# A change to a kernel

A Trainium2 kernel in raw Bass. Each change is traced through the code before it is run; then its result is given, and at the end why.

## The inputs

From the reference program:

~~~python
kernel_name = 'mk_flamingo_gated_d1_seqx_r2_c97a7b'
~~~

The reference program's inputs, by name, type and shape:

~~~text
x: float32 [8, 224, 512]
ctx_1024: float32 [8, 750, 512]
mask_Bx1xSxS2_ik0: int32 [8, 1, 224, 750]
g_xattn: float32 [1]
g_ffn: float32 [1]
L0_xattn_W_q: float32 [512, 512]
L0_xattn_W_k: float32 [512, 512]
L0_xattn_W_v: float32 [512, 512]
L0_xattn_W_o: float32 [512, 512]
L0_ffn_gate_w: float32 [8, 512]
L0_ffn_w_gate: float32 [8, 2048, 512]
L0_ffn_w_up: float32 [8, 2048, 512]
L0_ffn_w_down: float32 [8, 512, 2048]
~~~

## The kernel

This version passes the check below. Parts that the changes do not touch are left out, as marked.

~~~python
from contextlib import ExitStack
import concourse.bass as bass
from concourse import mybir
F32 = mybir.dt.float32
F32R = mybir.dt.float32r
BF16 = mybir.dt.bfloat16
I32 = mybir.dt.int32
U32 = mybir.dt.uint32
ALU = mybir.AluOpType
ACT = mybir.ActivationFunctionType
AX_X = mybir.AxisListType.X
ds = bass.ds
B, S, D = 8, 224, 512
S2 = 750
H, DK = 16, 32
E, I = 8, 2048
TOPK = S // E * 2
P = 128
DC = D // P
QP, QC = 112, S // 112
KP, KC = 125, S2 // 125
KN = 376
SK = 2 * KN
HG, NG = 4, H // 4
# ... lines 25 to 40 left out
C_COS = C_ID + P
C_SIN = C_COS + S
# ... lines 43 to 50 left out
def after(eng, sem, value):
    if not (isinstance(value, int) and value <= 0):
        eng.wait_ge(sem, value)
def program(nc, ctxT, x, maskq, maskt, wk, wv, wq, wo, gatew, gx, gf, wstream, consts, rotations, out):
# ... lines 55 to 58 left out
    with ExitStack() as top:
        def sem(name):
            return top.enter_context(nc.semaphore(name))
        def sb(stack, name, shape, dt=F32):
            return stack.enter_context(nc.sbuf_tensor(name, shape, dt))
        def ps(stack, name, shape, dt=F32):
# ... lines 65 to 67 left out
        cos, sin = cst[:, C_COS:C_COS + S], cst[:, C_SIN:C_SIN + S]
# ... lines 69 to 76 left out
def project_context(nc, sem, sb, ps, ctxT, wk, wv, wq, wq_sb, wq_in, gx, gf, consts, rotations, kd, vd, cst, gains):
    with ExitStack() as st:
# ... lines 79 to 82 left out
        rot = sb(st, "rot", [P, 2, SK])
        cos, sin = rot[:, 0], rot[:, 1]
# ... lines 85 to 112 left out
        with nc.Block() as block:
            @block.sync
            def _(sp):
                def hold(s_, v_):
                    sp.wait_ge(s_, v_)
                    sp.nop(nofuse=True)
# ... lines 119 to 130 left out
                def pair(i, last):
# ... lines 132 to 151 left out
                for s in range(2):
                    sp.wait_ge(k_stored[s], 16 * B * NG // 2)
# ... lines 154 to 156 left out
            def _(pool):
                pool.dma_start(rot[:], rotations).then_inc(consts_in, 16)
# ... lines 159 to 163 left out
            def _(act):
                def high_w(k, c):
# ... lines 166 to 169 left out
                    nc.scalar.activation(w_hi[:, k, c], wraw[:, k, c], ACT.Copy).then_inc(wsplit_hi, 1)
                def high_ctx(i, j, c):
# ... lines 172 to 176 left out
                    nc.scalar.activation(c_hi[j][:, c, 0:S2], c_raw[j][:, c, :], ACT.Copy).then_inc(ctx_hi, 1)
                def high_k(i, j, g):
                    act.wait_ge(ksum_done, group(i, j, g) + 1)
                    after(act, k_stored[g % 2], 16 * turn(i, j, g))
                    nc.scalar.activation(k_split[g % 2][:, 0], k_cos[g % 2][:], ACT.Copy).then_inc(khi_done, 1)
                def copy_v(i, j, c):
# ... lines 183 to 185 left out
                    nc.scalar.activation(v_out[:, :, c], v_ps[(KC * j + c) % 4][0:KP, :].rearrange("p (a n) -> p a n", a=2),
                                         ACT.Copy).then_inc(v_copied, 1)
                def pair(i, last):
# ... lines 189 to 208 left out
            def _(dve):
# ... lines 210 to 220 left out
                def rotate(i, j, g, between):
                    n, s = group(i, j, g), g % 2
                    raw = k_ps[s][:, :, 0:KN]
                    def halves(t):
                        return t.rearrange("p (a n) -> p a n", a=2)
                    after(dve, klo_done[s], turn(i, j, g))
                    dve.wait_ge(k_made, n + 1)
                    dve.nop(nofuse=True)
                    nc.vector.stream_shuffle(halves(k_rot[s][:]), raw, ROTATE).then_inc(krot_done, 1)
                    nc.vector.tensor_tensor(halves(k_cos[s][:]), raw, halves(cos), ALU.mult).then_inc(k_free[s], 1)
                    dve.wait_ge(krot_done, n + 1)
                    nc.vector.tensor_tensor(k_rot[s][:], k_rot[s][:], sin, ALU.mult).then_inc(ksin_done, 1)
                    between()
                    dve.wait_ge(k_free[s], turn(i, j, g) + 1)
                    dve.wait_ge(ksin_done, n + 1)
                    nc.vector.tensor_tensor(k_cos[s][:], k_cos[s][:], k_rot[s][:], ALU.add).then_inc(ksum_done, 1)
                def pair(i, last):
# ... lines 238 to 255 left out
            def _(pe):
# ... lines 257 to 281 left out
                def pair(i, first):
# ... lines 283 to 298 left out
F_XT, F_Q, F_USES = 0, 2, 4
R_Y, R_XNT, R_LOGIT, R_USES = 0, 2, 4, 5
ROUNDS = TOPK // 8
MLEAD = HG + 1
# ... lines 303 to 308 left out
def attend(nc, sem, sb, ps, x, maskq, maskt, wq_sb, wq_in, wo, gatew, kd, vd, xn_rows, out, cst, ident,
           cos, sin, gains, gate_all, row_all):
    with ExitStack() as st:
# ... lines 312 to 315 left out
        qs = sb(st, "qs", [P, H, S], F32R)
        vs, ones = [sb(st, f"vs{j}", [KP, KC, VH * DK]) for j in range(2)], sb(st, "ones", [KP, DK])
        mq_raw, mt_raw = sb(st, "mq_raw", [QP, QC, S2], I32), sb(st, "mt_raw", [KP, KC, S], I32)
        mq = sb(st, "mq", [QP, QC, SK])
        mt = [sb(st, f"mt{j}", [KP, KC, S], BF16) for j in range(2)]
        x_t, x_res = sb(st, "x_t", [QP, QC, D]), sb(st, "x_res", [QP, QC, D])
        stats, mv, rstd = sb(st, "stats", [QP, QC, 6]), sb(st, "mv", [QP, 2, QC, 2]), sb(st, "rstd", [QP, 2, QC])
# ... lines 323 to 330 stand in the diff
        e_t = [sb(st, f"e_t{j}", [KP, KC // 2, PAIR]) for j in range(2 * HG)]
        c_vs, cx = sb(st, "c_vs", [P, 2, PAIR]), sb(st, "cx", [P, NG, S])
        x2 = x_res
        x2o, xn2 = sb(st, "x2o", [QP, QC, D]), sb(st, "xn2", [QP, QC, D])
        flag = sb(st, "flag", [QP, 4, QC])
        lg, ex = sb(st, "lg", [QP, QC, E]), sb(st, "ex", [QP, QC, E])
        aff = sb(st, "aff", [QP, QC, B, E])
        lmax, lsum = sb(st, "lmax", [QP, QC]), sb(st, "lsum", [QP, QC])
        aff8 = [sb(st, f"aff8_{j}", [BE, S]) for j in range(2)]
        top_v, top_i = sb(st, "top_v", [BE, TOPK]), sb(st, "top_i", [BE, TOPK], U32)
        m_ps = [ps(st, f"m_ps{j}", [P, 2, 512]) for j in range(2)]
        s_ps = [ps(st, f"s_ps{j}", [P, 512]) for j in range(2)]
        o_ps, w_ps = ps(st, "o_ps", [P, 512]), ps(st, "w_ps", [P, 512])
        att_in, sel_set, fill_set = sem("att_in"), sem("sel_set"), sem("fill_set")
        x_in, mq_in, mt_in, xres_in = sem("x_in"), sem("mq_in"), sem("mt_in"), sem("xres_in")
# ... lines 346 to 348 left out
        qs_in = [sem(f"qs_in{j}") for j in range(NG)]
        ahead_step, rest_step, flag_step = sem("ahead_step"), sem("rest_step"), sem("flag_step")
        soft_step = sem("soft_step")
        mv_done = [sem(f"mv_done{j}") for j in range(2)]
        var_done, rstd_done = sem("var_done"), [sem(f"rstd_done{j}") for j in range(2)]
        xn_done, xn2_done = sem("xn_done"), sem("xn2_done")
# ... lines 355 to 361 stand in the diff
        pv_done, copied = sem("pv_done"), sem("copied")
        cx_done, recip_done, ones_set = sem("cx_done"), sem("recip_done"), sem("ones_set")
        lsub_done, lexp_done, aff_done = sem("lsub_done"), sem("lexp_done"), sem("aff_done")
        x2o_done, rows_stored, out_stored = sem("x2o_done"), sem("rows_stored"), sem("out_stored")
# ... lines 366 to 369 left out
        def exp_at(b, h, pc):
            if pc < 0:
                h, pc = h - 1, pc + KC // 2
            if h < 0:
                b, h = b - 1, h + H
# ... lines 375 to 384 left out
        with nc.Block() as block:
            @block.sync
            def _(sp):
                def hold(s_, v_):
                    if not (isinstance(v_, int) and v_ <= 0):
                        sp.wait_ge(s_, v_)
                        sp.nop(nofuse=True)
# ... lines 392 to 401 left out
                def load_x(b):
                    hold(xn_done, QC * b)
                    sp.dma_start(x_t[:], x[ds(b, 1)].rearrange("o p c n -> p (o c) n")).then_inc(x_in, 16)
# ... lines 405 to 407 left out
                def load_mt(b):
                    hold(mt_done, b)
                    sp.dma_start(mt_raw[:], maskt[ds(b, 1)].rearrange("o p c n -> p (o c) n")).then_inc(mt_in, 16)
# ... lines 411 to 413 left out
                def start():
# ... lines 415 to 418 left out
                    load_mt(0)
# ... lines 420 to 423 left out
                    load_x(1)
                def body(b, j, first, last):
                    for t in range(0, H, 2):
                        if t + 6 < H:
# ... lines 428 to 433 stand in the diff
                            load_v(b, 1)
                        if t == 4 and not last:
# ... lines 436 to 443 stand in the diff
                    load_res(B - 1)
                    sp.wait_ge(x_in, 16 * (B + 1))
                every_batch(sp, start, body, end)
            @block.gpsimd
            def _(pool):
                def hold(s_, v_):
                    if not (isinstance(v_, int) and v_ <= 0):
                        pool.wait_ge(s_, v_)
                        pool.nop(nofuse=True)
                def stack_q(b, g):
                    hold(qlo_done, b + 1)
                    hold(s_made, NST * (b - 1) + KC // 2 * (g * HG + HG))
                    for r, part in ((0, q_hi), (1, q_hi), (2, q_lo)):
                        pool.dma_start(qs[r * WAYS:r * WAYS + WAYS, g * HG:g * HG + HG, :].bitcast(F32),
                                     part[g * DK:g * DK + DK].bitcast(F32)).then_inc(qs_in[g], 16)
                def root(b, which, before):
                    hold(mv_done[which], b + 1)
# ... lines 461 to 466 stand in the diff
                def store_rows(b):
                    hold(xn2_done, QC * b + QC)
                    pool.dma_start(xn_rows.rearrange("(b c p) n -> b p c n", b=B, c=QC)[ds(b, 1)].rearrange("o p c n -> p (o c) n"),
                                   xn2[:]).then_inc(rows_stored, 16)
                def start():
                    nc.gpsimd.memset(minus_half[:], -0.5).then_inc(fill_set, 1)
                    nc.gpsimd.memset(mq[:, :, S2:SK], MASKED).then_inc(fill_set, 1)
                    nc.gpsimd.memset(mx[:], 0.0).then_inc(fill_set, 1)
# ... lines 475 to 505 stand in the diff
            @block.scalar
            def _(act):
                def copy_rows(n, free, sems):
                    for s_, v_ in sems:
                        after(act, s_, v_)
                    nc.scalar.activation(xT[:, n], w_ps[:, 0:2 * S], ACT.Copy).then_inc(free, 1)
                def x_columns(b, n):
# ... lines 513 to 523 stand in the diff
                def neg_max(b, g):
                    u = neg_use(g)
                    act.wait_ge(m_made, made(b, u))
                    nc.scalar.activation(qs[3 * WAYS:P, g * HG:g * HG + HG, :],
                                         m_ps[u % 2][3 * WAYS:P, 0:1, 0:S].broadcast_to((WAYS, HG, S)),
                                         ACT.Copy, scale=-1.0).then_inc(m_free[u % 2], 1)
                def exp(b, h, pc):
                    n = h * (KC // 2) + pc
                    act.wait_ge(s_made, NST * b + n + 1)
                    if h % HG == 0 and pc == 0:
                        after(act, pv_done, NG * b + h // HG - 1)
                    nc.scalar.activation(e_t[h % (2 * HG)][:, pc], s_ps[n % 2][0:KP, 0:PAIR], ACT.Exp, scale=SCALE).then_inc(exp_at(b, h, pc)[0], 1)
                def copy_ctx(b, q):
                    act.wait_ge(pv_done, NG * b + q + 1)
                    after(act, cx_done, NG * b + q - 1)
                    nc.scalar.activation(c_vs[:, q % 2], o_ps[:, 0:PAIR], ACT.Copy).then_inc(copied, 1)
# ... lines 540 to 542 left out
                def start():
                    for n in range(2):
                        x_columns(0, n)
# ... lines 546 to 555 stand in the diff
                    for t in range(H):
                        for pc in range(KC // 2):
                            exp(b, t, pc)
                            if pc == KC // 2 - 1 and t % HG == HG - 1:
                                if t < H - 1:
                                    neg_max(b, t // HG + 1)
                                elif not last:
                                    neg_max(b + 1, 0)
                            if pc == 0 and t % HG == 0:
                                if t >= 2 * HG:
# ... lines 566 to 582 stand in the diff
                        copy_ctx(B - 1, q)
                    for n in range(2):
                        x2_columns(B - 1, n)
# ... lines 586 to 588 left out
            def _(dve):
                def hold(s_, v_):
                    if not (isinstance(v_, int) and v_ <= 0):
                        dve.wait_ge(s_, v_)
                        dve.nop(nofuse=True)
# ... lines 594 to 598 left out
                def moments(b, which, src):
                    for c in range(QC):
                        ins = nc.vector.bn_stats(stats[:, c], src[:, c])
                    done(ins, ahead_step if which == 0 else rest_step, b + 1, alone=True)
                    for c in range(QC):
                        ins = nc.vector.bn_aggr(mv[:, which, c], stats[:, c])
                    ins.then_inc(mv_done[which], 1)
                def norm(b, which, src, dst, s_):
                    dve.wait_ge(rstd_done[which], b + 1)
                    dve.wait_ge(mv_done[which], b + 1)
                    for c in range(QC):
                        nc.vector.tensor_scalar(dst[:, c], src[:, c], mv[:, which, c, 0:1], rstd[:, which, c:c + 1],
                                                ALU.subtract, ALU.mult).then_inc(s_, 1)
                def mask_queries(b):
                    dve.wait_ge(mq_in, 16 * b + 16)
                    for qc in range(QC):
                        u = max_use(H - 1, qc)
                        after(dve, m_free[u % 2], freed(b - 1, u))
                    nc.vector.tensor_scalar(mq[:, :, 0:S2], mq_raw[:], 0, MASKED, ALU.is_equal, ALU.mult).then_inc(mq_done, 1)
                def mask_keys(b, j):
                    dve.wait_ge(mt_in, 16 * b + 16)
                    after(dve, *exp_at(b - 2, H - 1, KC // 2 - 1))
                    nc.vector.tensor_scalar(mt[j][:], mt_raw[:], 0, MASKED, ALU.is_equal, ALU.mult).then_inc(mt_done, 1)
                def maxima(b, h):
# ... lines 623 to 625 left out
                    if hh == 0:
                        g_, b_ = (g - 2, b) if g >= 2 else (g + 2, b - 1)
                        after(dve, m_made, made(b_, neg_use(g_)))
                    for qc in range(QC):
                        u = max_use(h, qc)
                        dve.wait_ge(m_made, made(b, u))
                        hold(m_free[u % 2], freed(b, u) - 1)
# ... lines 633 to 659 stand in the diff
                    done(nc.vector.tensor_scalar(flag[:, 0], mx[:, (NG - 1) % 2, :, 3 * WAYS], MASKED / 2, None, ALU.is_lt), flag_step, 5 * b + 1)
                    done(nc.vector.tensor_scalar(flag[:, 1], flag[:, 0], -1.0, 1.0, ALU.mult, ALU.add), flag_step, 5 * b + 2)
                    done(nc.vector.reciprocal(flag[:, 2], flag[:, 1]), flag_step, 5 * b + 3)
                    done(nc.vector.tensor_scalar(flag[:, 3], flag[:, 2], 0.0, None, ALU.mult), flag_step, 5 * b + 4)
                    done(nc.vector.tensor_scalar(flag[:, 1], flag[:, 0], -4.0, None, ALU.mult), flag_step, 5 * b + 5)
                def residual(b, c):
                    dve.wait_ge(xres_in, 16 * b + 16)
                    dve.wait_ge(rest_made, R_USES * b + R_Y + c + 1)
                    nc.vector.scalar_tensor_tensor(out=x2[:, c], in0=w_ps[0:QP, :], scalar=gains[0:QP, 0:1], in1=x_res[:, c],
                                                   op0=ALU.mult, op1=ALU.add).then_inc(rest_free, 1)
                def x2_out(b):
# ... lines 671 to 678 stand in the diff
                    dve.wait_ge(rest_made, R_USES * b + R_LOGIT + 1)
                    nc.vector.tensor_copy(lg[:], w_ps[0:QP, 0:QC * E].rearrange("p (c e) -> p c e", c=QC)).then_inc(rest_free, 1)
                    dve.wait_ge(rest_free, R_USES * b + R_LOGIT + 2)
                    done(nc.vector.tensor_reduce(lmax[:], lg[:], AX_X, ALU.max), soft_step, SOFT * b + 1)
                    nc.vector.tensor_tensor(lg[:], lg[:], lmax[:].rearrange("p (c o) -> p c o", o=1).broadcast_to((QP, QC, E)), ALU.subtract).then_inc(lsub_done, 1)
                def affinity(b):
                    dve.wait_ge(lexp_done, b + 1)
                    done(nc.vector.tensor_reduce(lsum[:], ex[:], AX_X, ALU.add), soft_step, SOFT * b + 2)
                    done(nc.vector.reciprocal(lsum[:], lsum[:]), soft_step, SOFT * b + 3)
                    done(nc.vector.tensor_tensor(ex[:], ex[:], lsum[:].rearrange("p (c o) -> p c o", o=1).broadcast_to((QP, QC, E)), ALU.mult), soft_step, SOFT * b + 4)
                    for c in range(QC):
                        nc.vector.tensor_scalar(aff[:, c, ds(b, 1), :].rearrange("p o e -> p (o e)"), ex[:, c], flag[:, 1, c:c + 1], None,
                                                ALU.add).then_inc(aff_done, 1)
                def rounds():
                    dve.wait_ge(rest_made, R_USES * B + 1)
                    nc.vector.tensor_copy(aff8[0][:], w_ps[0:BE, 0:S]).then_inc(rest_free, 1)
                    hold(rest_free, R_USES * B + 2)
# ... lines 696 to 700 left out
                    for k, col in enumerate((C_EVEN, C_ODD)):
                        half = cst[0:BE, col:col + 1]
                        nc.vector.tensor_scalar(gate_all[:, k], top_v[:], half, None, ALU.mult)
                        nc.vector.tensor_scalar(row_all[:, k], top_i[:], cst[0:BE, C_BASE:C_BASE + 1], half, ALU.add, ALU.mult)
                SOFT = 4
                def start():
                    nc.vector.memset(o_ps[:], 1.0).then_inc(sel_set, 1)
                    nc.vector.memset(flag[:], 0.0).then_inc(rest_free, 1)
                    dve.wait_ge(x_in, 16)
# ... lines 710 to 775 stand in the diff
                    affinity(b)
                    rounds()
                every_batch(dve, start, body, end)
            @block.tensor
            def _(pe):
                def take_slot(b, u):
                    after(pe, m_free[u % 2], freed(b, u) - 1)
                def turn(src, n, s_):
                    for c in range(2 * n, 2 * n + 2):
                        for qc in range(QC):
                            a = c % 2 * S + qc * QP
                            mm = nc.tensor.transpose(w_ps[:, a:a + QP], src[:, qc, c * P:c * P + P], ident[0:QP, 0:QP])
                    mm.then_inc(s_, 1)
                def turn_x(b, n):
                    if n == 0:
                        pe.wait_ge(rest_free, 1 if isinstance(b, int) and b < 2 else R_USES * (b - 2) + 1)
                    else:
                        pe.wait_ge(ahead_free, F_USES * b + F_XT + n)
                    pe.wait_ge(xn_done, QC * (b + 1))
                    turn(xn, n, ahead_made)
                def project_q(b, n):
                    pe.wait_ge(ahead_free, F_USES * b + F_Q + n)
                    for g in range(2 * n, 2 * n + 2):
                        for c in range(DC):
                            mm = nc.tensor.matmul(w_ps[:, g % 2 * S:g % 2 * S + S], wq_sb[:, c, g * P:g * P + P],
                                                  xT[:, c // 2, c % 2 * S:c % 2 * S + S], start=(c == 0), stop=(c == DC - 1))
                    mm.then_inc(ahead_made, 1)
                def project_out(b, qc, last):
                    if qc == 0:
                        pe.wait_ge(ahead_free, F_USES * (B if last else b + 3))
                    pe.wait_ge(rest_free, R_USES * b + R_Y + qc + 1)
                    pe.wait_ge(cx_done, NG * (b + 1))
                    for q in range(NG):
                        mm = nc.tensor.matmul(w_ps[0:QP, :], cx[:, q, qc * QP:qc * QP + QP], wo_sb[:, q, :],
                                              start=(q == 0), stop=(q == NG - 1))
                    mm.then_inc(rest_made, 1)
                def turn_x2(b, n):
                    pe.wait_ge(rest_free, R_USES * b + R_XNT + n + 1)
                    pe.wait_ge(xn2_done, QC * (b + 1))
                    turn(xn2, n, rest_made)
                def logits(b):
                    pe.wait_ge(rest_free, R_USES * b + R_LOGIT + 1)
                    for qc in range(QC):
                        for c in range(DC):
                            mm = nc.tensor.matmul(w_ps[0:QP, qc * E:qc * E + E],
                                                  xT[:, c // 2, c % 2 * S + qc * QP:c % 2 * S + qc * QP + QP],
                                                  gw_sb[:, c, :], start=(c == 0), stop=(c == DC - 1))
                    mm.then_inc(rest_made, 1)
                def turn_affinity():
                    pe.wait_ge(rest_free, R_USES * B + 1)
                    pe.wait_ge(aff_done, QC * B)
                    for qc in range(QC):
                        mm = nc.tensor.transpose(w_ps[0:BE, qc * QP:qc * QP + QP], aff[:, qc].rearrange("p b e -> p (b e)"), ident[0:QP, 0:QP])
                    mm.then_inc(rest_made, 1)
# ... lines 830 to 864 left out
                def values(b, q, part):
                    a, quad = q // 2, q % 2
                    if part == 0:
# ... lines 868 to 870 left out
                        for pc in range(1, KC // 2):
                            pe.wait_ge(*exp_at(b, HG * q + HG - 1, pc))
# ... lines 873 to 899 left out
                def body(b, j, first, last):
                    for t in range(H):
# ... lines 902 to 934 left out
                        else:
                            max_scores(0)
                            next_scores(0)
                            next_scores(1)
                            max_scores(1)
# ... lines 940 to 955 stand in the diff
                    for part in range(HG):
                        values(b, NG - 1, part)
                    for qc in range(QC):
                        project_out(b, qc, True)
                    for n in range(2):
                        turn_x2(b, n)
                    logits(b)
                    turn_affinity()
                every_batch(pe, start, body, end)
def experts(nc, sem, sb, ps, wstream, xn_rows, out_rows, cst, ident, gains, gate_all, row_all):
    with ExitStack() as st:
# ... lines 967 to 984 left out
        turned, gates_ready, idx_ready = sem("turned"), sem("gates_ready"), sem("idx_ready")
# ... lines 986 to 995 left out
        with nc.Block() as block:
            @block.sync
            def _(sp):
                def hold(s_, v_):
                    sp.wait_ge(s_, v_)
                    sp.nop(nofuse=True)
# ... lines 1002 to 1012 left out
            def _(pool):
                def hold(s_, v_):
                    if not (isinstance(v_, int) and v_ <= 0):
                        pool.wait_ge(s_, v_)
                        pool.nop(nofuse=True)
# ... lines 1018 to 1024 left out
                def scatter(e):
# ... lines 1026 to 1030 left out
                    for g in range(RG):
                        pool.indirect_dma_start(out_rows, bass.IndirectOffsetOnAxis(scatter_i[:, g:g + 1], 0), y_sb[:, g, :], None,
                                                compute_op=ALU.add).then_inc(scattered, 16)
# ... lines 1034 to 1043 left out
            def _(act):
                def split_w(e, u):
# ... lines 1046 to 1048 left out
                    nc.scalar.activation(w_hi[s][:], w_raw[s][:], ACT.Copy).then_inc(whi_done, 1)
                def split_x(e):
                    act.wait_ge(x_turned, e + 1)
                    for c in range(DC):
                        nc.scalar.activation(xs_hi[:, c], gu_ps[c][:, 0:SLOTS], ACT.Copy).then_inc(xhi_done, 1)
# ... lines 1054 to 1059 left out
                def expert(e, first, last):
                    for u in range(NU):
                        if not (last and u + LEAD >= NU):
                            split_w(*ahead(e, u))
                        if u < GU:
# ... lines 1065 to 1067 left out
                            nc.scalar.activation(h_hi[:, u], hid[u % 2][:], ACT.Copy).then_inc(hhi_done, 1)
# ... lines 1069 to 1075 left out
                    for d in range(DC // 2):
                        nc.scalar.activation(y_cols[:, d], y_ps[d][:, 0:SLOTS], ACT.Copy).then_inc(cols_act, 1)
# ... lines 1078 to 1087 left out
            def _(dve):
# ... lines 1089 to 1096 left out
                def scale_rows(e):
                    dve.wait_ge(y_turned, e + 1)
                    for g in range(RG // 2, RG):
                        nc.vector.tensor_scalar(y_sb[:, g], y_ps[g][0:RP, :], gate_t[:, ds(e, 1), g:g + 1].rearrange("p o g -> p (o g)"),
                                                None, ALU.mult).then_inc(y_dve, 1)
                def expert(e, first, last):
                    for u in range(NU):
                        if not (last and u + LEAD >= NU):
                            split_w(*ahead(e, u))
                        if u < GU:
                            dve.wait_ge(silu_done, GU * e + u + 1)
                            nc.vector.tensor_tensor(hid[u % 2][:], silu[u % 2][:], gu_ps[u % 2 * 2 + 1][:, 0:SLOTS],
                                                    ALU.mult).then_inc(hid_done[u % 2], 1)
# ... lines 1110 to 1120 left out
                dve.wait_ge(turned, 1)
                nc.vector.tensor_scalar(gate_t[:].rearrange("p e g -> p g e"), gu_ps[0][0:RP, 0:RG * E].rearrange("p (g e) -> p g e", g=RG),
                                        gains[0:RP, 1:2], None, ALU.mult).then_inc(gates_ready, 1)
# ... lines 1124 to 1135 left out
            def _(pe):
# ... lines 1137 to 1192 left out
                mm.then_inc(turned, 1)
# ... lines 1194 to 1250 left out
~~~

## The check

Each version is built for the chip and then run in the instruction-level simulator with its race detector on. The run must end, and the outputs must be finite and agree with the reference within bounds. A version can fail by a data race, a semaphore race, a deadlock, NaN or inf, wrong values, a read of memory that it has not written, or a refusal by the build. The simulator fills memory that was never written with NaN and refuses most reads of bytes that still belong to an earlier tile. The race detector takes semaphore waits and drains, with what follows from them, as order. Queue order serves between TensorE's matmuls and transposes, except in the row-tile case below; on another engine it does not order a compute instruction's write after an earlier compute instruction's read, whatever the distance. It also counts as data races, when nothing orders them, two engines on one PSUM bank and 32-partition quadrant, reads included; two matmuls from different row tiles of one tiling mode into one bank and quadrant; and two Pool instructions in which different Q7 cores both read or both write the same 16 partitions, the cores being counted from each operand's start partition. A wait on an engine's compute instruction covers its earlier compute instructions. Most reads of SBUF or PSUM bytes last written under another tensor's name are refused, padding included.

## Change 1, to the kernel above

~~~diff
--- before.py
+++ after.py
@@ -323,8 +323,7 @@
         var, minus_half = sb(st, "var", [QP, QC]), sb(st, "minus_half", [QP, QC])
         xn = sb(st, "xn", [QP, QC, D])
         xT = sb(st, "xT", [P, 2, 2 * S])
-        q_raw, q_rot = sb(st, "q_raw", [P, NG, S]), sb(st, "q_rot", [P, NG, S])
-        q_cos = sb(st, "q_cos", [P, NG, S])
+        q_rot, q_cos = sb(st, "q_rot", [P, NG, S]), sb(st, "q_cos", [P, NG, S])
         q_hi, q_lo = sb(st, "q_hi", [P, NG, S], F32R), sb(st, "q_lo", [P, NG, S], F32R)
         junk = [sb(st, f"junk{j}", [QP, SK]) for j in range(2)]
         mx = sb(st, "mx", [QP, 2, QC, P])
@@ -355,7 +354,7 @@
         m_made, m_free = sem("m_made"), [sem(f"m_free{j}") for j in range(2)]
         ahead_made, ahead_free = sem("ahead_made"), sem("ahead_free")
         rest_made, rest_free = sem("rest_made"), sem("rest_free")
-        qrot_done, qcos_done, qsin_done, qsum_done = sem("qrot_done"), sem("qcos_done"), sem("qsin_done"), sem("qsum_done")
+        qrot_done, qsin_done, qsum_done = sem("qrot_done"), sem("qsin_done"), sem("qsum_done")
         qhi_done, qlo_done = sem("qhi_done"), sem("qlo_done")
         s_made = sem("s_made")
         exp_done = [[sem(f"exp_done{g}{j}") for j in range(2)] for g in range(2)]
@@ -428,6 +427,8 @@
                             load_k(b, t + 6)
                         elif not last:
                             load_k(b + 1, t + 6 - H)
+                        if t == 0 and not last:
+                            load_mt(b + 1)
                         if t == 2 and not last:
                             load_mq(b + 1)
                         if t == 4:
@@ -436,8 +437,6 @@
                             load_x(b + 2)
                         if t == 4 and not first:
                             load_res(b - 1)
-                        if t == 6 and not last:
-                            load_mt(b + 1)
                         if t == 12 and not last:
                             load_v(b + 1, 0)
                 def end():
@@ -461,6 +460,13 @@
                     nc.gpsimd.tensor_scalar(var[:], mv[:, which, :, 1], EPS, None, ALU.add).then_inc(var_done, 1)
                     hold(var_done, before + 1)
                     nc.gpsimd.tensor_tensor(rstd[:, which], var[:], minus_half[:], ALU.pow).then_inc(rstd_done[which], 1)
+                def sines(b, n):
+                    hold(qrot_done, 2 * b + n + 1)
+                    rot = q_rot[:, 2 * n:2 * n + 2]
+                    nc.gpsimd.tensor_tensor(rot, rot, sin[:, None, 0:S].broadcast_to((P, 2, S)), ALU.mult).then_inc(qsin_done, 1)
+                def normalise(b, q):
+                    hold(recip_done, NG * b + q + 1)
+                    nc.gpsimd.tensor_tensor(cx[:, q], c_vs[:, q % 2, 0:S], cx[:, q], ALU.mult).then_inc(cx_done, 1)
                 def store_out(b):
                     hold(x2o_done, QC * b + QC)
                     pool.dma_start(out[ds(b, 1)].rearrange("o (c p) n -> p (o c) n", c=QC), x2o[:]).then_inc(out_stored, 16)
@@ -475,31 +481,43 @@
                     nc.gpsimd.memset(ones[:], 1.0).then_inc(ones_set, 1)
                     hold(fill_set, 3)
                     root(0, 0, 0)
+                    for n in range(2):
+                        sines(0, n)
                     for g in range(NG):
                         stack_q(0, g)
+                    root(1, 0, 1)
                 def body(b, j, first, last):
                     for t in range(H):
+                        if not first:
+                            if t == 0:
+                                stack_q(b, NG - 1)
+                            if t in (0, 1, 4):
+                                normalise(b - 1, (1, 2, None, None, 3)[t])
+                            if t == 10:
+                                root(b - 1, 1, 2 * b + 1)
+                            if t == 11:
+                                store_rows(b - 1)
+                            if t == 12:
+                                store_out(b - 1)
                         if not last:
-                            if t == 0:
-                                root(b + 1, 0, b + 1 if first else 2 * b)
-                        if t == 0 and not first:
-                            stack_q(b, NG - 1)
-                        if not last:
+                            if t in (3, 5):
+                                sines(b + 1, t // 2 - 1)
                             if t == 8:
                                 stack_q(b + 1, 0)
                                 stack_q(b + 1, 1)
-                        if not first:
-                            if t == 9:
-                                root(b - 1, 1, 2 * B - 2 if last else 2 * b + 1)
-                                store_out(b - 1)
-                                store_rows(b - 1)
-                        if not last:
                             if t == 11:
                                 stack_q(b + 1, 2)
+                        if t == 12:
+                            normalise(b, 0)
+                        if not last:
+                            if t == 14:
+                                root(b + 2, 0, 2 if first else 2 * b + 2)
                 def end():
-                    root(B - 1, 1, 2 * B - 1)
+                    for q in range(1, NG):
+                        normalise(B - 1, q)
+                    root(B - 1, 1, 2 * B)
+                    store_rows(B - 1)
                     store_out(B - 1)
-                    store_rows(B - 1)
                     pool.wait_ge(out_stored, 16 * B)
                     pool.wait_ge(rows_stored, 16 * B)
                 every_batch(pool, start, body, end)
@@ -513,11 +531,8 @@
                     copy_rows(n, ahead_free, ((ahead_made, F_USES * b + F_XT + n + 1), (rest_free, R_USES * (b - 2) + 1)))
                 def x2_columns(b, n):
                     copy_rows(n, rest_free, ((rest_made, R_USES * b + R_XNT + n + 1),))
-                def queries(b, n):
-                    act.wait_ge(ahead_made, F_USES * b + F_Q + n + 1)
-                    nc.scalar.activation(q_raw[:, 2 * n:2 * n + 2].rearrange("p c s -> p (c s)"), w_ps[:, 0:2 * S], ACT.Copy).then_inc(ahead_free, 1)
                 def high_q(b):
-                    act.wait_ge(qsum_done, 2 * b + 2)
+                    act.wait_ge(qsum_done, b + 1)
                     for g in range(NG):
                         after(act, qs_in[g], 48 * b)
                     nc.scalar.activation(q_hi[:], q_cos[:], ACT.Copy).then_inc(qhi_done, 1)
@@ -546,10 +561,8 @@
                     nc.scalar.activation(ks[3 * WAYS:P, 0:HG], cst[3 * WAYS:P, C_KSEL:C_KSEL + HG, None].broadcast_to((WAYS, HG, SK)),
                                          ACT.Copy).then_inc(sel_set, 1)
                     nc.scalar.activation(identb[:], ident, ACT.Copy).then_inc(sel_set, 1)
-                    queries(0, 0)
                     nc.scalar.activation(ks[3 * WAYS:P, HG:KSLOTS], cst[3 * WAYS:P, C_KSEL:C_KSEL + HG, None].broadcast_to((WAYS, HG, SK)),
                                          ACT.Copy).then_inc(sel_set, 1)
-                    queries(0, 1)
                     high_q(0)
                     neg_max(0, 0)
                 def body(b, j, first, last):
@@ -566,17 +579,14 @@
                                     copy_ctx(b, t // HG - 2)
                                 elif not first:
                                     copy_ctx(b - 1, t // HG + 2)
-                        if not last:
-                            if t in (2, 3):
+                            if pc == 0 and t in (2, 3) and not last:
                                 x_columns(b + 1, t - 2)
-                            if t in (4, 5):
-                                queries(b + 1, t - 4)
-                            if t == 7:
+                            if pc == 1 and t == 8 and not last:
                                 high_q(b + 1)
                         if not first:
-                            if t in (11, 12):
-                                x2_columns(b - 1, t - 11)
-                            if t == 13:
+                            if t in (12, 13):
+                                x2_columns(b - 1, t - 12)
+                            if t == 15:
                                 logit_exp(b - 1)
                 def end():
                     for q in range(2, NG):
@@ -633,27 +643,28 @@
                         nc.vector.tensor_tensor_reduce(junk[u % 2][:].rearrange("p (a n) -> p a n", a=2), m_ps[u % 2][0:QP, :, 0:KN],
                                                        mq[:, qc].rearrange("p (a n) -> p a n", a=2), 1.0, -3e38, ALU.add, ALU.max,
                                                        mx[:, g % 2, qc, 3 * WAYS + hh:3 * WAYS + hh + 1]).then_inc(m_free[u % 2], 1)
-                def recip_sums(b, q):
+                def invert(b, q):
                     dve.wait_ge(copied, NG * b + q + 1)
+                    after(dve, rest_made, R_USES * (b - 1) + R_Y + QC)
                     nc.vector.reciprocal(cx[:, q], c_vs[:, q % 2, S:PAIR]).then_inc(recip_done, 1)
-                def normalise(b, q):
-                    dve.wait_ge(recip_done, NG * b + q + 1)
-                    nc.vector.tensor_tensor(cx[:, q], c_vs[:, q % 2, 0:S], cx[:, q], ALU.mult).then_inc(cx_done, 1)
-                def rotate(b, n):
-                    u, pair = 2 * b + n, slice(2 * n, 2 * n + 2)
-                    raw, rot, turned = q_raw[:, pair], q_rot[:, pair], q_cos[:, pair]
-                    dve.wait_ge(ahead_free, F_USES * b + F_Q + n + 1)
-                    nc.vector.tensor_tensor(turned, raw, cos[:, None, 0:S].broadcast_to((P, 2, S)), ALU.mult).then_inc(qcos_done, 1)
+                def turn_q(b, n):
+                    rot, turned = q_rot[:, 2 * n:2 * n + 2], q_cos[:, 2 * n:2 * n + 2]
+                    raw = w_ps[:, 0:2 * S].rearrange("p (c s) -> p c s", c=2)
+                    after(dve, qhi_done, b)
+                    after(dve, qlo_done, b)
+                    dve.wait_ge(ahead_made, F_USES * b + F_Q + n + 1)
+                    dve.nop(nofuse=True)
                     nc.vector.stream_shuffle(rot, raw, ROTATE).then_inc(qrot_done, 1)
-                    dve.wait_ge(qrot_done, u + 1)
-                    nc.vector.tensor_tensor(rot, rot, sin[:, None, 0:S].broadcast_to((P, 2, S)), ALU.mult).then_inc(qsin_done, 1)
-                    dve.wait_ge(qcos_done, u + 1)
-                    dve.wait_ge(qsin_done, u + 1)
-                    nc.vector.tensor_tensor(turned, turned, rot, ALU.add).then_inc(qsum_done, 1)
+                    nc.vector.tensor_tensor(turned, raw, cos[:, None, 0:S].broadcast_to((P, 2, S)), ALU.mult).then_inc(ahead_free, 1)
+                def add_q(b):
+                    dve.wait_ge(ahead_free, F_USES * b + F_USES)
+                    dve.wait_ge(qsin_done, 2 * b + 2)
+                    nc.vector.tensor_tensor(q_cos[:], q_cos[:], q_rot[:], ALU.add).then_inc(qsum_done, 1)
                 def low_q(b):
                     dve.wait_ge(qhi_done, b + 1)
                     nc.vector.tensor_tensor(q_lo[:], q_cos[:], q_hi[:], ALU.subtract).then_inc(qlo_done, 1)
                 def flags(b):
+                    after(dve, aff_done, QC * b)
                     for qc in range(QC):
                         u = max_use(H - 1, qc)
                         dve.wait_ge(m_free[u % 2], freed(b, u))
@@ -671,8 +682,6 @@
                     dve.wait_ge(rest_free, R_USES * b + R_Y + 3)
                     for c in range(QC):
                         nc.vector.tensor_scalar(x2o[:, c], x2[:, c], flag[:, 3, c:c + 1], None, ALU.add).then_inc(x2o_done, 1)
-                    dve.nop(nofuse=True)
-                    moments(b, 1, x2)
                 def norm_2(b):
                     norm(b, 1, x2, xn2, xn2_done)
                 def logits(b):
@@ -710,66 +719,76 @@
                     moments(0, 0, x_t)
                     norm(0, 0, x_t, xn, xn_done)
                     for n in range(2):
-                        rotate(0, n)
+                        turn_q(0, n)
+                    add_q(0)
                     low_q(0)
                     dve.wait_ge(fill_set, 3)
                     mask_queries(0)
                     for h in range(MLEAD):
                         maxima(0, h)
                     mask_keys(0, 0)
+                    next_moments(1)
+                    next_norm(1)
+                def next_moments(b):
+                    dve.wait_ge(x_in, 16 * (b + 1))
+                    dve.wait_ge(xn_done, QC * b)
+                    moments(b, 0, x_t)
+                def next_norm(b):
+                    dve.wait_ge(ahead_made, F_USES * b)
+                    norm(b, 0, x_t, xn, xn_done)
                 def body(b, j, first, last):
                     for t in range(H):
-                        if not last:
-                            if t == 0:
-                                dve.wait_ge(x_in, 16 * (b + 2))
-                                moments(b + 1, 0, x_t)
-                            if t + MLEAD == H:
-                                mask_queries(b + 1)
-                        if not first:
-                            if t in (8, 9):
-                                residual(b - 1, t - 8)
-                            if t == 13:
-                                logits(b - 1)
+                        if not last and t + MLEAD == H:
+                            mask_queries(b + 1)
                         if t + MLEAD < H:
                             maxima(b, t + MLEAD)
                         elif not last:
                             maxima(b + 1, t + MLEAD - H)
                         if not last:
-                            if t == 0:
-                                dve.wait_ge(ahead_made, F_USES * (b + 1))
-                                norm(b + 1, 0, x_t, xn, xn_done)
-                            if t in (6, 7):
-                                rotate(b + 1, t - 6)
+                            if t == 2:
+                                mask_keys(b + 1, 1 - j)
+                            if t in (3, 5):
+                                turn_q(b + 1, t // 2 - 1)
+                            if t == 6:
+                                add_q(b + 1)
                             if t == 8:
                                 low_q(b + 1)
+                            if t == 13:
+                                next_moments(b + 2)
+                            if t == 14:
+                                next_norm(b + 2)
+                        if t == 12:
+                            invert(b, 0)
+                        if not first:
+                            if t in (0, 1, 4):
+                                invert(b - 1, (1, 2, None, None, 3)[t])
+                            if t in (7, 8):
+                                residual(b - 1, t - 7)
+                            if t == 9:
+                                dve.wait_ge(rest_free, R_USES * (b - 1) + R_Y + 3)
+                                dve.nop(nofuse=True)
+                                moments(b - 1, 1, x2)
                             if t == 10:
-                                mask_keys(b + 1, 1 - j)
-                        if not first:
-                            if t in (1, 5):
-                                recip_sums(b - 1, t // HG + 2)
-                            if t in (2, 6):
-                                normalise(b - 1, t // HG + 2)
-                            if t == 9:
+                                norm_2(b - 1)
+                            if t == 11:
                                 x2_out(b - 1)
-                                norm_2(b - 1)
-                            if t == 13:
+                            if t == 14:
+                                logits(b - 1)
+                            if t == H - 1:
                                 affinity(b - 1)
-                            if t == H - 1:
                                 dve.wait_ge(out_stored, 16 * b)
                                 dve.wait_ge(rows_stored, 16 * b)
-                        if t in (9, 13):
-                            recip_sums(b, t // HG - 2)
-                        if t in (10, 14):
-                            normalise(b, t // HG - 2)
-                        if t == 13:
+                        if t == H - 1:
                             flags(b)
                 def end():
                     b = B - 1
-                    for q in range(2, NG):
-                        recip_sums(b, q)
-                        normalise(b, q)
+                    for q in range(1, NG):
+                        invert(b, q)
                     residual(b, 0)
                     residual(b, 1)
+                    dve.wait_ge(rest_free, R_USES * b + R_Y + 3)
+                    dve.nop(nofuse=True)
+                    moments(b, 1, x2)
                     x2_out(b)
                     norm_2(b)
                     logits(b)
@@ -940,16 +959,16 @@
                             next_scores(2)
                             last_values()
                         if not last:
-                            if t in (1, 2):
-                                turn_x(b + 1, t - 1)
-                            if t in (3, 4):
-                                project_q(b + 1, t - 3)
+                            if t in (0, 1):
+                                turn_x(b + 1, t)
+                            if t in (2, 4):
+                                project_q(b + 1, t // 2 - 1)
                         if not first:
-                            if t in (7, 8):
-                                project_out(b - 1, t - 7, last)
-                            if t in (10, 11):
-                                turn_x2(b - 1, t - 10)
-                            if t == 12:
+                            if t in (6, 7):
+                                project_out(b - 1, t - 6, last)
+                            if t in (11, 12):
+                                turn_x2(b - 1, t - 11)
+                            if t == 13:
                                 logits(b - 1)
                 def end():
                     b = B - 1
~~~

### Trace

1. The hunks in order.
- Buffers: `q_raw` goes; `q_rot`, `q_cos` stay [P, NG, S].
- Semaphores: `qcos_done` goes.
- SP: `load_mt(b + 1)` moves from t == 6 to t == 0.
- Pool: new `sines` (q_rot, sin) and `normalise` (cx, c_vs). `start` gains sines and `root(1, 0, 1)`. The body is reordered, and `root(b + 2, 0, ...)` is at t == 14.
- ACT: `queries` goes. `high_q` waits `qsum_done >= b + 1`, and moves to t == 8, pc == 1. `x2_columns` moves to t 12, 13, `logit_exp` to 15.
- DVE: `invert`, `turn_q`, `add_q`, `next_moments`, `next_norm`; `flags` gains a wait on aff_done; the body is reordered.
- PE: turn_x at 0, 1; project_q at 2, 4; project_out at 6, 7; turn_x2 at 11, 12; logits at 13.

2. Operand legality. `sines` and `normalise` on Pool use q_rot, sin (from cst), c_vs and cx, all SBUF, so the no-PSUM rule holds. `turn_q` reads `w_ps[:, 0:2 * S]` as its single PSUM tensor. cos is SBUF, and stream_shuffle from PSUM to SBUF already appears in `rotate`. The output dtype is F32 in SBUF. Shapes: raw [P,2,224], rot [P,2,224], cos broadcast [P,2,224]; they agree.

3. The w_ps rotation for ahead_free. Per batch F_USES = 4: F_XT 0, 1 by ACT copy_rows, F_Q 2, 3 now by DVE's cosine multiply. `project_q(b, n)` waits `ahead_free >= 4b + 2 + n`. For n = 1 that is 4b + 3, met by the multiply of turn_q(b,0). Does that multiply cover the shuffle, which also reads w_ps? The shuffle is earlier on the same engine, and a wait on an engine's compute instruction covers its earlier compute instructions. It closes. Mixed incrementers of ahead_free: ACT gives 4b+1 and 4b+2, DVE 4b+3 and 4b+4. DVE's increments follow `ahead_made >= 4b + 3`, which follows PE's wait 4b + 2, and ACT's next follow ahead_made 4b+5. They are ordered.

4. turn_x(b,0) needs w_ps free: `rest_free >= 1` for b < 2, else `R_USES * (b - 2) + 1`. For x2 of batch b-2, rest_free 5(b-2)+1 is only the count before batch b-2's rest uses. Order on w_ps between ahead uses of b+1 and rest uses of b-1: in body b, ahead(b+1) runs at t 0..4, then rest(b-1) at t 6..13. turn_x(b+1,0) waits 5(b-1)+1, the count after rest(b-2) ends. Rest_free counts 1 + 5 per batch, so it says rest(b-2) is complete. turn_x(b+1, 0) waits with argument b+1: 5(b-1)+1. It agrees. project_out(b-1,0) waits `ahead_free >= 4((b-1)+3) = 4(b+2)`, that is all of ahead(b+1). Good. For `last`, argument 4B, all ahead uses made. Good.

5. Does turn_x(b,0) at b = 1 need ahead(0) done? In body 0, turn_x(1,0) writes w_ps after turn_q(0,1) reads it. Its waits are rest_free >= 1 and `xn_done >= QC * 2 = 4`. xn_done 4 comes from next_norm(1), later on DVE than turn_q(0,1). A wait on DVE covers it. For b >= 2: xn(b+1) is written at t == 14 of body b-1, after turn_q(b) at t 5 on DVE; rest_free is beyond that too. It closes.

6. xn and x_t. next_norm(b) writes xn; the last reads are turn_x(b-1,1). It waits `ahead_made >= F_USES * b` = all of ahead(b-1). For start, next_norm(1) waits 4: project_q(0,1) done, fine. In body b at t 14, next_norm(b+2) waits 4(b+2): project_q(b+1,1), at PE t 4. Good. x_t: load_x(b) holds xn_done QC*b, so batch b's load follows norm(b-1). next_moments(b) waits x_in 16(b+1). SP loads x(1) in start and x(b+2) at an early t of body b; next_moments(b+2) waits 16(b+3). Good. `b + 2` in body b when not last: at b = B-2, index B is fetched. Is load_x(B) present? The SP `end` waits `x_in, 16 * (B + 1)`, which indicates loads up to index B; the guard is in line 435, left out. x[ds(B,1)] would be out of bounds for 8 batches unless x is padded.

7. Test that: SP loads x(0), x(1), then `load_x(b + 2)` for not-last b, so 2 + 7 = 9 loads, 16*9 = 16(B+1). So the passing code loads a ninth block under either padding or a modulo arrangement outside the printed lines; the ninth load's index is unchanged by the diff. In the old text load_x(B) held `xn_done QC*B` and nobody consumed it. Now next_norm(8) consumes it. Effects: ahead B computed: moments(8,0), root(8,0), norm(8). xn_done reaches 18; PE waits are ge and its top is QC*B. ok. In body 6, next_norm(8) waits `ahead_made >= 32`, project_q(7,1), in body 6. It arrives.

8. Pool root and var_done. `root(b, which, before)` waits mv_done and `hold(var_done, before + 1)`. Sequence: root(0,0,0), root(1,0,1), so 2 used. Body 0: t 14 root(2,0,2): third. Body 1: t 10 root(0,1, 2b+1 = 3): fourth; t 14 root(3,0, 2b+2 = 4): fifth. Body 2: root(1,1,5), root(4,0,6). Body 6: root(5,1,13), root(8,0,14). Body 7: t 10 root(6,1, 15). End: root(7,1, 16 = 2B). All agree.

9. mv_done and rstd reuse. mv[:,0] is written by next_moments(b+2) at t 13; its prior readers are Pool's root(b+1,0) and DVE norm(b+1). `dve.wait_ge(xn_done, QC * b)` covers norm(b-1) by the index, and norm waited on rstd_done[0], which covers Pool's read of mv. rstd[:,0] written by root(b+2,0) after mv_done[0] >= b+3, itself after norm(b+1) by that wait. Good. stats is shared between moments 0 and 1, all on DVE: bn_stats at t == 9 (rest) writes after bn_aggr reads of t == 13 earlier. The order of bn_stats after a DVE read: moments(b-1,1) is preceded at t 9 by a wait on rest_free 5(b-1)+3, which is incremented by residual(b-1,1), later on DVE than the aggr. A wait on it covers the earlier ones. moments(b+2,0) at t 13: the wait xn_done QC*(b+2) is from norm(b+1) in body b-1; does it cover aggr(b-1,1) at t 9 of body b? No. But norm_2 at t 10 waits rstd_done[1], from Pool after mv_done[1], a DVE aggr completion. It closes. For start: moments(1,0) waits xn_done 2, norm after aggr. Good.

10. `dve.wait_ge(xn_done...)` then moments(…): bn_stats reads x_t; fine. mv[:,1] aggr at t 9: earlier readers norm_2(b-2) on DVE and Pool. The rest_free wait covers norm_2(b-2), earlier on DVE. norm_2 had waited on rstd. Good. The xn2 write by norm_2(b-1): readers are store_rows(b-2), waited by `rows_stored, 16 * b` at t 15 of body b. In body b, wait rows_stored 16b: stores 0..b-1. Store_rows(b-1) at Pool t 11 of body b. PE's turn_x2(b-2): rest chain, xn2 overwritten after rest_made waits at logits(b-2). Good.

11. x2o: x2_out(b-1) writes after out_stored; store_out holds x2o_done. x2 = x_res: load_res(b-1) at SP t 4 of body b; its hold line is left out, and it is the one that must now cover norm_2(b-2), moments and x2_out(b-2). x2_out now comes after norm_2, so a hold on xn2_done alone would miss x2_out's reads; a hold on x2o_done alone would cover norm_2 only since DVE's norm_2 is earlier. Before the diff norm_2 was after x2_out. The line is in 411 to 413, left out.

12. However, DVE at t 15 waits out_stored 16b, and SP at t 4 of the next body does not depend on it directly unless through other holds. load_mt(b+1) at t == 0 holds `mt_done, b + 1`; mask_keys(b,..) at DVE t 2 of body b-1. load_mq(b + 1) at t == 2 holds presumably mq_done, whose mask_queries(b) is at DVE t 11 of body b-1, b+1 count. load_k waits scores through t of body b at PE, which need m_ps-based maxima of DVE: DVE MLEAD ahead. SP at t 4 loads k for t+4+... earlier keys freed by scores of head t-ish in body b, dependent on DVE `maxima` of b, after x2_out at t 11 of body b-1. So DVE's order covers x2_out through that chain also. Closed to the extent printed.

13. load_mt moved: deadlock? At body b t 0 it holds mt_done b+1. mt_done b+1 is mask_keys(b), in start for b = 0: DVE's mask_keys(0,0) needs `mt_in` 16, loaded in start. That comes after maxima(0, 0..4), which need K loaded by start: heads up to 5 (t + 6 ahead). Before reaching SP body t=0's load_mt it also does load_k(6), 7. Holding at mt_done 1 blocks SP until DVE finishes maxima(0,4), whose scores need K slots loaded in start; load_k ahead by 6 serves them. For b >= 1: mask_keys(b) at t 2 of body b-1, well past. Good. mask_keys(b+1) at t 2 waits `exp_at(b - 1, H - 1, 4-ish)` with call b+1-2 = b-1: the exps of batch b-1, finished before body b on ACT. PE's adding of mt[1-j] for batch b-1 precedes those exps. mt_in 16(b+2) is available. Good.

14. q chain. turn_q(b,n) writes q_rot and q_cos after `qhi_done, b` and `qlo_done, b`: the last readers of q_cos are high_q(b-1), low_q(b-1). q_rot's last reader: add_q(b-1), on DVE, before low_q. Covered. Pool's sines(b,0) holds `qrot_done, 2b+1`, writes in place on rot 0:2, while turn_q(b,1) writes 2:4: disjoint. DVE turn_q t 3 and 5; Pool t 3, 5; PE t 2, 4. add_q waits ahead_free 4b+4 and qsin_done 2b+2. In the q_cos add, all cosine multiplies are covered. high_q waits qsum b+1. Good. Stale `cos`/`sin`: shared constants, loaded earlier.

15. Deadlock trial, start. Pool start: root(0,0,0); sines(0,0) needs shuffle(0,0), needing PE project_q(0,0) after ACT x_columns. ACT then does high_q(0) after add_q(0). stack_q(0,g) needs low_q(0). DVE's mask_queries needs fill_set 3, set earlier. Pool root(1,0,1) waits mv_done[0] >= 2, from next_moments(1), after maxima 0..4 on DVE. maxima(0,4) needs m_made from PE: g = 1, whose hh == 0 with g_ = 3, b_ = -1. Pool has nothing the maxima need behind root(1). stack_q precedes. ACT neg_max(0,0) needs made. next_norm(1) waits rstd_done[0] >= 2. x(1) load in start holds xn_done 2. Fine.

16. Body trial for b = 1. Pool t 0: stack_q(1,3): holds `s_made, NST*0 + 3*16` = 48, or scores up to all of head 15 of batch 0, which PE finishes around the end of body 0. PE's early turn_x(2) and project_q(2) at t 0..4 depend on DVE xn(2), done at body 0 t 14 on DVE, with rstd from Pool t 14 of body 0. Pool before that: normalise(0,0) at t 12 needs invert(0,0) at DVE t 12, needing ACT copied(0,0). ACT copy_ctx(b,0) at t 8, pc 0, needing pv_done 1. Fine. DVE t 14 next_norm waits Pool t 14, whose t 11 stack_q(b+1,2) holds s_made for group 2 of batch b: 3*4*3 = 36 steps, heads 0..11. PE's scores run ahead of exp; heads through 11 finish by t 10 or 11 of PE. DVE at t 14 has done maxima up to b+1, h = 3 (t+5-16): those need PE's max scores for b+1 group 0, using stack_q(b+1,0), fine. Group 1 at t 15. No circle is visible: of DVE's maxima PE t 11 needs only those through h about 16 (t 11 + 5), whose DVE place is t 11, and turn_x2(b - 1, 0) needs norm_2(b - 1) at t 10, after residual(b - 1, 1) on DVE; all of these are below 14.

17. invert at t 12 for q = 0, and t 0, 1, 4 for q = 1, 2, 3. c_vs holds two slots: copy_ctx(b,q) waits `cx_done, NG*b + q - 1`. ACT copy_ctx(b,0) at t 8, (b,1) at t 12, (b,2) at next t 0, (b,3) at next t 4. copy_ctx(b,2) at ACT t 0 waits cx_done 4b+1, from normalise(b,0), Pool t 12: fine. copy_ctx(b,3) at t 4 waits 4b+2, from normalise(b,1), Pool next t 0, after stack_q(b+1,3), s_made for batch b all. Invert (b,1) on DVE t 0. Fine. copy_ctx(b+1,0) at t 8 waits cx_done 4(b+1)-1 = 3 of batch b, normalise(b,2). Good; invert also reads c_vs, and normalise waits recip. Invert(b-1,3) at DVE t 4 waits copied, ACT t 4 pc 0 needs pv_done 4b. DVE stalls until ACT t 4 of body b; ACT needs PE's values(b-1,3), done by PE by about t 3. PE's progress needs DVE's maxima(b, up to 9), emitted before the invert in each t. Good.

18. The cx write against project_out: invert waits `rest_made, 5(b-1) + 2`, project_out(b-1,1), PE t 7 of body b; invert(b,0) at DVE t 12. For b = 0 the argument is negative, skipped by `after`, if b is an int; body may be run as a loop with register b, but `first` is presumably peeled. PE project_out(b-1, 0) waits `cx_done, NG*b`, normalise(b-1,3) at Pool t 4. PE t 6 needs turn_q(b+1,1) at DVE t 5, ahead_free 4(b+2). DVE t 5 precedes. residual(b-1,0) at DVE t 7, after maxima of t 7. Fine. Cross engine WAW in cx: Pool writes after recip_done; next invert is ordered through rest_made and cx_done.

19. flags: `after(dve, aff_done, QC * b)`, placed at t 15 after affinity(b-1), the latter reading flag[:,1]. aff_done total after affinity(b-1) = 2b. Good. x2_out(b-1) reads flag[:,3] at t 11, before flags(b). flags writes flag[:,0] first, previous readers done. mx: flags reads mx[:, 1, :, 96] at t 15, while it must be read before mx slot 1's column 96 is rewritten. mx column index `3 * WAYS + hh`, slot g % 2.

20. Who rewrites mx[:, 1, qc, 3*WAYS]? maxima(b+1, h = 4), g = 1, hh = 0. DVE runs maxima(b+1, t+5-16): h = 4 at t = 15, before flags(b) at t 15. In the old code flags was at t == 13, when maxima had reached h = 2. So flags(b) now sees what maxima(b+1, 4) left. Is maxima at t = 15 really h 4? MLEAD = HG + 1 = 5, t + MLEAD - H = 15 + 5 - 16 = 4; g = h // HG = 1 (the `g` line is left out, yet `hh == 0` and `g % 2` fix it), hh = 0. Column 96 of slot 1 was that of group 3 (NG - 1) % 2 = 1, head 12. So it is overwritten with batch b+1's maximum for both qc, not last only.

21. Consequence. flags(b) tests `mx < MASKED / 2`, whether query rows are wholly masked, for batch b. Now for b = 0..6 it tests batch b+1's row, and flag(7) is right in the last body. The wait `m_free[u % 2], freed(b, u)` there is met. The flags feed `flag[:, 3]` (0 times the reciprocal, NaN for an all-masked row) into x2o, and `flag[:, 1]` (-4) into the affinities. If no row is wholly masked in any batch, flag[:,0] is 0 everywhere and the value does not matter. With a flamingo mask over 750 keys, a wholly masked row is unlikely. Such a row would also make the reference NaN, which the check on finite outputs excludes. A mask applied with MASKED leaves ordinary rows far above MASKED / 2. So the wrong batch gives the same zeros.

22. Race side of that: flags reads and maxima writes are both DVE; maxima(b+1,4) writes mx column before the read, and the read waits m_free of freed(b,·), an earlier count, which does not cover the maxima(b+1,4) writes. The race detector wants waits between same-engine writes and reads: queue order is excused only on TensorE. The m_free semaphore at freed(b,u) is met by batch b's uses; maxima(b+1,4) increments later values. Is there any other wait between them? maxima(b+1,4), t 15, for qc = 0, 1, then `affinity(b-1)` waits lexp_done (ACT), soft_step of DVE's own `done` instructions: `done(ins, soft_step, ...)` evidently increments and waits for the tensor_reduce, which is later on DVE than the maxima. A wait on it covers its earlier ones. So for not first, the order holds.

23. For first, b = 0: affinity is not run at t 15. At t 15 DVE issues maxima(1,4), then flags(0): `after(dve, aff_done, 0)` skipped; `m_free` waits at freed(0, max_use(15, qc)), met long before by maxima(0,15) at t 10. Then tensor_scalar reads `mx[:, 1, :, 96]` straight after maxima(1,4)'s qc 0 and qc 1 writes of mx[:,1,qc,96]. Between the two reduces, `hold(m_free[u % 2], freed(b, u) - 1)` at qc = 1 waits the other slot's previous use, not qc 0's own. No wait covers maxima(1,4) qc 1's write. Read-after-write on DVE with nothing between is unordered; the Trainium skill measures such a statistic read stale. The first body has `first` true and `last` false, so maxima(b + 1, 4) does run.
Branches at t 15 for b = 0: t + MLEAD < H false, not last true; t == 12 no; not first no; `if t == H - 1: flags(b)`. Confirmed.

24. Weighing. Semaphore counts, the w_ps hand-over and the Pool roots close. The fault is flags(0) at t 15 reading the mx column that maxima(1, 4) has just written, with no covering wait; it is certain on every schedule. A wrong-batch flag would likely be invisible in values. Forecast: the race detector reports a data race on `mx`.

Verdict before the run: it fails with a data race (chance of passing: 9 in 100).

### Result

The version failed with a data race.

~~~text
RaceCondition: Single-core race (core 0)
READ(mx) without proper synchronization with prior op WRITE(mx) which is DVE instruction #318, but this READ is only synchronized with DVE instructions through #315.
Prior Instruction I-3669 : DVE TENSOR_TENSOR_REDUCE_ADD_MAX out=[dt.float32@junk1_set:[[752, 112], [1, 752]], dt.float32@mx_set+352:[[512, 112], [1, 1]]] in=[dt.float32@m_ps1_set:[[1024, 112], [512, 2], [1, 376]], dt.float32@mq_set:[[1504, 112], [1, 752]], -300000000000000000000000000000000000000, 1] isa_opcode=174 verify=True op_name=TENSOR_TENSOR_REDUCE_ADD_MAX rd1_en=True subdim=0 shape=CustomDveShape.TTSS imm2=0.0 row=1 perf_max=0 stateful=False 
Current Instruction I-3676 : DVE TensorScalarPtr wait:S[m_free0]>=18 out=[dt.float32@flag_set:[[8, 112], [1, 2]]] in=[dt.float32@mx_set+352:[[512, 112], [128, 2]], -633825300114114700000000000000] op0=AluOpType.is_lt reverse0=False op1=AluOpType.bypass reverse1=False apply_transpose=False is_tensor_scalar_addr=False is_scalar_tensor_tensor=False is_tensor_tensor_scan=False negate_second_output=False  update:S[flag_step]++1
~~~

## Trying a fix

Steps 20 and 23 found this. In body 0 `maxima(1, 4)` writes `mx+352`, that is slot 1, qc 1, column 96, as DVE #318. `flags(0)` reads it while synchronised only through #315, its wait being `m_free0 >= 18`. The early read must be split off, because `affinity(b - 1)` still needs `flag[:, 1]` at t == 15.

~~~diff
--- before.py
+++ after.py
@@ -664,10 +664,11 @@
                     dve.wait_ge(qhi_done, b + 1)
                     nc.vector.tensor_tensor(q_lo[:], q_cos[:], q_hi[:], ALU.subtract).then_inc(qlo_done, 1)
-                def flags(b):
-                    after(dve, aff_done, QC * b)
+                def masked(b):
                     for qc in range(QC):
                         u = max_use(H - 1, qc)
                         dve.wait_ge(m_free[u % 2], freed(b, u))
                     done(nc.vector.tensor_scalar(flag[:, 0], mx[:, (NG - 1) % 2, :, 3 * WAYS], MASKED / 2, None, ALU.is_lt), flag_step, 5 * b + 1)
+                def flags(b):
+                    after(dve, aff_done, QC * b)
                     done(nc.vector.tensor_scalar(flag[:, 1], flag[:, 0], -1.0, 1.0, ALU.mult, ALU.add), flag_step, 5 * b + 2)
                     done(nc.vector.reciprocal(flag[:, 2], flag[:, 1]), flag_step, 5 * b + 3)
@@ -760,4 +761,6 @@
                         if t == 12:
                             invert(b, 0)
+                        if t == 13:
+                            masked(b)
                         if not first:
                             if t in (0, 1, 4):
~~~

At t == 13 column 96 of slot 1 still holds batch b's head 12, and the `m_free` waits cover `maxima(b, 15)` from t == 10. Only `flags` reads `flag[:, 0]`, so writing it early disturbs nothing, and the `flag_step` counts keep their order. The later rewrite of `mx` should follow the wait that `done` likely makes. The remaining risk is a second fault behind the first, perhaps at the left-out hold of `load_res`. Chance of passing: 77 in 100.

The patched version stopped with an error in the simulator.

~~~text
ValueError: sem-ge-reg wait on semaphore #172 (rest_made) compares with register DVE_tmp_3724 = -3, which the hardware reads as unsigned 4294967293. A wait value must be between 0 and 2147483647.
~~~

### A second try, on top of the first

The first fault no longer shows, and another one that it hid does. The message names `rest_made` and a DVE wait value of -3. In `invert` that value is `R_USES * (b - 1) + R_Y + QC`, which with 5, 0 and 2 is 5b - 3, so it is -3 for batch 0. `after` drops a value at or below 0 only when it is an int. Body 0 calls `invert(0, 0)`, likely with an int. Body 1 calls `invert(b - 1, 1)` at t == 0, and its `b` is a register, so the negative value reaches the chip's comparison. The repair has to keep the value from going negative in a loop body and still order the `cx` writes after `project_out`. Only q == 0 needs the wait. It runs at t == 12 of body b, and q 1 to 3 follow it on DVE.

~~~diff
--- before.py
+++ after.py
@@ -646,5 +646,6 @@
                 def invert(b, q):
                     dve.wait_ge(copied, NG * b + q + 1)
-                    after(dve, rest_made, R_USES * (b - 1) + R_Y + QC)
+                    if q == 0:
+                        after(dve, rest_made, R_USES * (b - 1) + R_Y + QC)
                     nc.vector.reciprocal(cx[:, q], c_vs[:, q % 2, S:PAIR]).then_inc(recip_done, 1)
                 def turn_q(b, n):
~~~

With q == 0 the register value at body 1 is 2, and `invert(0, 0)` in body 0 still drops its -3 as an int. That wait counts `project_out(b - 1, 1)`, the last reader of all four `cx` blocks, so the later inverts of batch b are covered. Other printed waits that the change adds are not negative from b = 1 on. No count moves. The risk is a third fault in later bodies, likely around the left-out hold of `load_res`. Chance of passing: 77 in 100.

The patched version passed the check.

The run confirms both patches together, though not on a chip. They cure both faults and add no excess order. `flag[:, 0]` is again computed at t == 13, which gives up that part of the move to t == 15. Try 1 names "qc 1" for `mx+352`. The offset is 256 + 96, so it is the qc 0 write. Try 2 says that "Only q == 0 needs the wait". No call needs it: `residual(b - 1, 1)`, at t == 8 of body b, already makes DVE wait for the same `rest_made` count, 5b - 3, before `invert(b, 0)` at t == 12. The wait kept for q == 0 repeats that order. Two points were guesses at left-out lines: that `done` waits, and that body 0 has an int `b`.

## Why change 1 failed

The check above gives the first rule: it takes waits and drains as order, and queue order only between TensorE instructions, so on DVE queue order alone does not order a read after a write. The Trainium skill's VectorE page says such a read can be stale on trn2. The qc 1 write stands right before the read, so the hazard is real, but whether outputs change depends on wholly masked rows: not run.

In the passing kernel t == 13 came when `maxima` had reached batch b+1 head 2, in slot 0; slot 1 was still batch b's. The call at t == 15 also took the wrong batch's maximum, which the early read mends.

The second fault has another rule, stated by its message: a wait value may not be below 0. `after` screens ints alone, so a register expression has to stay at 0 or above at the first looped body, with `b - 1` put in where the call passes it. In the passing kernel `recip_sums` had no `rest_made` wait of its own: `residual(b - 1, 1)`, earlier in t == 9 of body b, made it before `recip_sums(b, 0)`.

The trace in hindsight. Steps 20 and 23 decided the first run: head 4 at t 15, then no covering wait in the first body. The reader's wait count is batch 0's (36 slot uses over two slots), which confirms body 0.

Step 18 missed the second fault. It saw the negative argument and dismissed it because `first` is presumably peeled, but it looked at `invert(b, 0)` alone. Body 1 calls `invert(b - 1, 1)`, whose batch is 0 while `b` is a register.

False: step 6, that the guard of `load_x(b + 2)` in line 435 is left out. It is printed: `if t == 4 and not last:`. Step 13, "exp_at(b - 1, H - 1, 4-ish)": the last argument is `KC // 2 - 1` = 2. Step 10 has a slip of one body: `norm_2(b - 1)` at t 10 of body b is ordered after `store_rows(b - 2)` by the `rows_stored` wait at t 15 of body b-1, not by the one at t 15 of body b.

Guesses: steps 11 and 12 on the left-out hold of `load_res`; step 13 on "load_k(6), 7", where one `load_k(b, t + 6)` is printed; step 22 on `done`; step 21 on the mask contents and the reference's NaN. How `x` can serve the ninth load of step 7 rests on unprinted lines.

The patched version passed with those left-out lines as they are, so none of them held a fault that the check reports. It leaves open whether later bodies of the failing version were ordered at the `mx` read, and whether the wrong batch's flag would show in values.

To carry over. When a read of a rotating buffer is moved later in a loop that runs ahead, compute which head and slot the writer has reached at the new trip, and check that the buffer still holds the value wanted and that some wait or drain before the read covers the last write to it, the first body included. When a wait is added, compute its value at the first looped body for every call, those that pass `b - 1` included, and look whether an earlier wait on the same engine already gives the order.
